# A change to a kernel

A Trainium2 kernel in Tile for eight cores. Each change is traced through the code before it is run; then its result is given, and at the end why.

## The inputs

From the reference program:

~~~python
kernel_name = 'mk_decoder_postln_d1_seqx_r4_0f1b91'
~~~

The reference program's inputs, by name, type and shape, before any split over the cores:

~~~text
x: bfloat16 [16, 256, 512]
ctx_2048: bfloat16 [16, 256, 512]
L0_attn_Wq: bfloat16 [512, 2048]
L0_attn_bq: bfloat16 [2048]
L0_attn_Wk: bfloat16 [512, 512]
L0_attn_bk: bfloat16 [512]
L0_attn_Wv: bfloat16 [512, 512]
L0_attn_bv: bfloat16 [512]
L0_attn_Wo: bfloat16 [2048, 512]
L0_attn_bo: bfloat16 [512]
L0_xattn_w: bfloat16 [512]
L0_xattn_u: bfloat16 [512]
L0_ffn_W: bfloat16 [512, 512]
L0_ffn_bias: bfloat16 [512]
L0_ffn_rw1: bfloat16 [64, 512]
L0_ffn_rb1: bfloat16 [64]
L0_ffn_rw2: bfloat16 [32, 64]
L0_ffn_rb2: bfloat16 [32]
L0_ffn_A: bfloat16 [16, 16, 512]
L0_ffn_B: bfloat16 [16, 512, 16]
L0_ffn_gates: bfloat16 [16]
~~~

## The kernel

This version passes the check below.

~~~python
import numpy as np
import ml_dtypes
import concourse.bass as bass
from concourse import mybir
from concourse.kernels.custom_comms.mesh import tile_mesh_allgather_device
BF = mybir.dt.bfloat16
F = mybir.dt.float32
U32 = mybir.dt.uint32
A = mybir.ActivationFunctionType
OP = mybir.AluOpType
RG = [list(range(8))]
SH = ("core_a", "core_b", "hbm")
H, HKV, D, G = 16, 4, 128, 4
SCALE = 0.25
EPS = 1e-5
def input_shard_spec():
    return {"x": (SH, None, None), "ctx_2048": (SH, None, None)}
def _consts():
    d = np.arange(128)
    eye = np.eye(128)
    rot = np.zeros((128, 128))
    rot[d[0::2], d[1::2]] = -1.0
    rot[d[1::2], d[0::2]] = 1.0
    theta = 1.0 / 10000.0 ** (np.arange(0, 128, 2, dtype=np.float64) / 128)
    ang = np.arange(256)[None, :] * np.repeat(theta, 2)[:, None]
    sgn = np.where(d % 2 == 0, -1.0, 1.0)[:, None]
    e0 = np.zeros((128, 128))
    e0[0, :] = 1.0
    iota = np.broadcast_to(np.repeat(np.arange(16), 16)[None, :], (128, 256))
    return np.concatenate([eye, rot.T, e0, np.cos(ang), np.sin(ang), sgn * np.sin(ang), iota],
                          axis=1).astype(ml_dtypes.bfloat16)
def kernel(tc, ins, outs):
    nc = tc.nc
    V, S, T, P, SY = nc.vector, nc.scalar, nc.tensor, nc.gpsimd, nc.sync
    with tc.sbuf_pool(name="cst", bufs=1) as cs, tc.sbuf_pool(name="wk", bufs=2) as wk, \
            tc.sbuf_pool(name="act", bufs=3) as ac, \
            tc.psum_pool(name="mm", bufs=3) as pm, tc.psum_pool(name="po", bufs=3) as po, \
            tc.psum_pool(name="tp", bufs=2) as tpp:
        S.preload_act_table_set("natural_log_exp_and_others")
        cst = cs.tile([128, 1408], BF, name="cst")
        xT = cs.tile([128, 4, 512], BF, tag="sC", name="xT")
        SY.dma_start_transpose(out=xT[:], in_=ins["x"][:].flatten_outer_dims())
        wk_s = cs.tile([128, 4, 512], BF, tag="sA", name="wk_s")
        SY.dma_start(out=wk_s[:], in_=ins["L0_attn_Wk"][:].rearrange("(n p) c -> p n c", p=128))
        vec = cs.tile([32, 128], BF, name="vec")
        V.memset(vec[:], 0.0)
        S.dma_start(out=vec[0:16, :], in_=ins["L0_attn_bq"][:].rearrange("(h d) -> h d", d=128))
        S.dma_start(out=vec[16:20, :], in_=ins["L0_attn_bk"][:].rearrange("(h d) -> h d", d=128))
        SY.dma_start(out=cst[:], in_=nc.inline_tensor(_consts(), name="tables")[:])
        S.dma_start(out=vec[20:24, :], in_=ins["L0_xattn_w"][:].rearrange("(h d) -> h d", d=128))
        S.dma_start(out=vec[24:28, :], in_=ins["L0_xattn_u"][:].rearrange("(h d) -> h d", d=128))
        S.dma_start(out=vec[28:29, 0:64], in_=ins["L0_ffn_rb1"][:].unsqueeze(0))
        wv_s = cs.tile([128, 4, 512], BF, tag="sB", name="wv_s")
        SY.dma_start(out=wv_s[:], in_=ins["L0_attn_Wv"][:].rearrange("(n p) c -> p n c", p=128))
        rowb = cs.tile([128, 3, 512], BF, name="rowb")
        P.memset(rowb[:], 0.0)
        for i, n in enumerate(("L0_attn_bv", "L0_attn_bo", "L0_ffn_bias")):
            S.dma_start(out=rowb[0:1, i, :], in_=ins[n][:].unsqueeze(0))
        wq_s = cs.tile([128, 4, 4, 512], BF, tag="bA", name="wq_s")
        for g in range(4):
            SY.dma_start(out=wq_s[:, g], in_=ins["L0_attn_Wq"][:, g * 512:(g + 1) * 512].rearrange("(n p) c -> p n c", p=128))
        wo_s = cs.tile([128, 16, 512], BF, tag="bB", name="wo_s")
        for q in range(2):
            SY.dma_start(out=wo_s[:, q * 8:(q + 1) * 8, :], in_=ins["L0_attn_Wo"][q * 1024:(q + 1) * 1024, :].rearrange("(n p) c -> p n c", p=128))
        xn = cs.tile([128, 4, 512], BF, name="xn")
        SY.dma_start(out=xn[:], in_=ins["x"][:].flatten_outer_dims().rearrange("(n p) c -> p n c", p=128))
        vT = cs.tile([128, 4, 512], BF, name="vT")
        SY.dma_start_transpose(out=vT[:], in_=ins["ctx_2048"][:].flatten_outer_dims())
        wT = cs.tile([128, 4, 512], BF, name="wT")
        SY.dma_start_transpose(out=wT[:], in_=ins["L0_ffn_W"][:])
        aT = cs.tile([128, 4, 256], BF, name="aT")
        SY.dma_start_transpose(out=aT[:], in_=ins["L0_ffn_A"][:].flatten_outer_dims())
        r1T = cs.tile([128, 4, 64], BF, name="r1T")
        SY.dma_start_transpose(out=r1T[:], in_=ins["L0_ffn_rw1"][:])
        bsb = cs.tile([128, 16, 4, 16], BF, name="bsb")
        SY.dma_start(out=bsb[:], in_=ins["L0_ffn_B"][:].rearrange("e (p j) r -> p e j r", j=4))
        rw2 = cs.tile([32, 64], BF, name="rw2")
        SY.dma_start(out=rw2[:], in_=ins["L0_ffn_rw2"][:])
        rg = cs.tile([128, 2, 16], BF, name="rg")
        SY.dma_start(out=rg[64:65, 0, :], in_=ins["L0_ffn_rb2"][0:16].unsqueeze(0))
        SY.dma_start(out=rg[64:65, 1, :], in_=ins["L0_ffn_gates"][:].unsqueeze(0))
        eye, rotT, e0 = (cst[:, i * 128:(i + 1) * 128] for i in range(3))
        cosb, sinb, sgnb = (cst[:, 384 + 256 * i:640 + 256 * i] for i in range(3))
        iota = cst[:, 1152:1408]
        def rep(tab, n):
            return tab.unsqueeze(1).to_broadcast([128, n, 256])
        def mm(shape=(128, 512), dt=F):
            return pm.tile(list(shape), dt, tag="mm", name="mm")
        epst = cs.tile([128, 1], F, name="epst")
        V.memset(epst[:], EPS)
        vp = tpp.tile([128, 32], BF, tag="tp", name="vp")
        T.transpose(vp[:], vec[:], eye[0:32, 0:32])
        vc = cs.tile([128, 32], F, name="vc")
        V.tensor_copy(out=vc[:], in_=vp[:])
        cn = cs.tile([128, 4], F, name="cn")
        V.tensor_tensor(out=cn[:], in0=vc[:, 20:24], in1=vc[:, 24:28], op=OP.add)
        V.tensor_scalar(out=cn[:], in0=cn[:], scalar1=-1.0, scalar2=None, op0=OP.mult)
        kr = cs.tile([128, 4, 512], BF, name="kr")
        kcs = {}
        def kproj(j):
            p = mm()
            for c in range(4):
                T.matmul(p[:], lhsT=wk_s[:, c, j * 128:(j + 1) * 128], rhs=xT[:, c, :], start=(c == 0), stop=(c == 3))
            kb = ac.tile([128, 2, 256], BF, tag="kb", name="kb", bufs=2)
            S.activation(out=kb[:], in_=p[:].rearrange("p (b t) -> p b t", b=2), func=A.Identity, bias=vc[:, 16 + j:17 + j])
            kc = ac.tile([128, 2, 256], BF, tag="kc", name="kc", bufs=3)
            ks = ac.tile([128, 2, 256], BF, tag="ks", name="ks", bufs=3)
            V.tensor_tensor(out=kc[:], in0=kb[:], in1=rep(cosb, 2), op=OP.mult)
            V.tensor_tensor(out=ks[:], in0=kb[:], in1=rep(sinb, 2), op=OP.mult)
            kcs[j] = kc, ks
        def krope(j):
            kc, ks = kcs[j]
            p1 = mm()
            T.matmul(p1[:], lhsT=eye, rhs=kc[:].rearrange("p b t -> p (b t)"), start=True, stop=False)
            T.matmul(p1[:], lhsT=rotT, rhs=ks[:].rearrange("p b t -> p (b t)"), start=False, stop=True)
            V.tensor_copy(out=kr[:, j, :], in_=p1[:])
        va = cs.tile([128, 4, 4, 130], BF, name="va")
        P.memset(va[:, :, :, 128:130], 1.0)
        def vproj(tt):
            p = mm()
            for c in range(4):
                T.matmul(p[:], lhsT=xT[:, c, tt * 128:(tt + 1) * 128], rhs=wv_s[:, c, :], start=(c == 0), stop=False)
            T.matmul(p[:], lhsT=e0, rhs=rowb[:, 0, :], start=False, stop=True)
            S.activation(out=va[:, tt, :, 0:128], in_=p[:].rearrange("p (j d) -> p j d", j=4), func=A.Copy)
        bp = cs.tile([128, 2, 128, 4], BF, name="bp")
        r2 = cs.tile([128, 16], BF, name="r2")
        hs = [cs.tile([128, 128], BF, name=f"hs{k}") for k in range(2)]
        def prep_ffn():
            for hf in range(2):
                tp = tpp.tile([128, 4, 128], BF, tag="tp", name="tpB")
                for o4 in range(4):
                    src = wk.tile([128, 128], BF, tag="bsrc", name="bsrc")
                    P.tensor_copy(out=src[:].rearrange("p (e r) -> p e r", r=16), in_=bsb[:, hf * 8:(hf + 1) * 8, o4, :])
                    T.transpose(tp[:, o4, :], src[:], eye)
                V.tensor_copy(out=bp[:, hf].rearrange("p a j -> p j a"), in_=tp[:])
            tp = tpp.tile([64, 32], BF, tag="tp", name="tpR")
            T.transpose(tp[:], rw2[:], eye[0:32, 0:32])
            P.memset(r2[64:128, :], 0.0)
            V.tensor_copy(out=r2[0:64, :], in_=tp[:, 0:16])
            V.tensor_tensor(out=r2[64:65, :], in0=rg[64:65, 0, :], in1=rg[64:65, 1, :], op=OP.add)
            for k in range(2):
                P.memset(hs[k][64:128, :], 0.0)
                P.memset(hs[k][64:65, :], 1.0)
        qr = [cs.tile([128, 4, 4, 256], BF, name=f"qr{b}") for b in range(2)]
        def qproj(b, g):
            qb = ac.tile([128, 4, 256], BF, tag="qb", name="qb")
            qw = ac.tile([128, 4, 256], BF, tag="qw", name="qw")
            for jp in range(2):
                p = mm((128, 2, 256))
                for jj in range(2):
                    j = jp * 2 + jj
                    for c in range(4):
                        T.matmul(p[:, jj, :], lhsT=wq_s[:, g, c, j * 128:(j + 1) * 128], rhs=xT[:, c, b * 256:(b + 1) * 256],
                                 start=(c == 0), stop=(c == 3))
                    S.activation(out=qb[:, j, :], in_=p[:, jj, :], func=A.Identity, bias=vc[:, g * 4 + j:g * 4 + j + 1])
            S.dma_start(out=qw[0:128:2], in_=qb[1:128:2])
            S.dma_start(out=qw[1:128:2], in_=qb[0:128:2])
            V.tensor_tensor(out=qr[b][:, g], in0=qb[:], in1=rep(cosb, 4), op=OP.mult)
            for jp in range(2):
                P.tensor_tensor(out=qw[:, jp * 2:jp * 2 + 2], in0=qw[:, jp * 2:jp * 2 + 2], in1=rep(sgnb, 2), op=OP.mult)
            V.tensor_tensor(out=qr[b][:, g], in0=qr[b][:, g], in1=qw[:], op=OP.add)
        on = [cs.tile([128, 4, 4, 128], BF, name=f"on{tt}") for tt in range(4)]
        rl = cs.tile([128, 2, 4, 2, 4], F, name="rl")
        def attn(b, g):
            P0 = ac.tile([128, 4, 256], BF, tag="P0", name="P0", bufs=2)
            P1 = ac.tile([128, 4, 128], BF, tag="P1", name="P1", bufs=2)
            q = qr[b][:, g]
            s0 = b * 256
            for jp in range(2):
                p = mm((128, 2, 256))
                for jj in range(2):
                    T.matmul(p[:, jj], lhsT=kr[:, jp * 2 + jj, s0:s0 + 128], rhs=q[:, jp * 2 + jj, :], start=True, stop=True)
                S.activation(out=P0[:, jp * 2:jp * 2 + 2, :], in_=p[:], func=A.Exp, scale=SCALE)
            P.affine_select(out=P0[:, :, 0:128], in_=P0[:, :, 0:128], pattern=[[0, 4], [1, 128]], compare_op=OP.is_ge, fill=0.0, base=0, channel_multiplier=-1)
            p = mm((128, 4, 128))
            for j in range(4):
                T.matmul(p[:, j], lhsT=kr[:, j, s0 + 128:s0 + 256], rhs=q[:, j, 128:256], start=True, stop=True)
            S.activation(out=P1[:], in_=p[:], func=A.Exp, scale=SCALE)
            P.affine_select(out=P1[:], in_=P1[:], pattern=[[0, 4], [1, 128]], compare_op=OP.is_ge, fill=0.0, base=0, channel_multiplier=-1)
            for th in range(2):
                for jp in range(2):
                    o = po.tile([128, 2, 256], F, tag="o", name="o")
                    for jj in range(2):
                        j = jp * 2 + jj
                        T.matmul(o[:, jj, 0:129], lhsT=P0[:, j, th * 128:(th + 1) * 128], rhs=va[:, b * 2, j, 0:129], start=True, stop=(th == 0))
                        if th == 1:
                            T.matmul(o[:, jj, 0:129], lhsT=P1[:, j, :], rhs=va[:, b * 2 + 1, j, 0:129], start=False, stop=True)
                    r = rl[:, b, g, th, jp * 2:jp * 2 + 2]
                    V.reciprocal(r, o[:, :, 128])
                    V.tensor_tensor(out=on[b * 2 + th][:, g, jp * 2:jp * 2 + 2, :], in0=o[:, :, 0:128],
                                    in1=r.unsqueeze(2).to_broadcast([128, 2, 128]), op=OP.mult)
        def ln(ps, out, fast=False):
            st = wk.tile([128, 6], F, tag="st", name="st")
            mv = wk.tile([128, 2], F, tag="mv", name="mv")
            V.bn_stats(out=st[:], in_=ps)
            V.bn_aggr(out=mv[:], in_=st[:])
            lv = wk.tile([128, 1], F, tag="lv", name="lv")
            S.activation(out=lv[:], in_=mv[:, 1:2], func=A.Ln, bias=epst[:])
            rs = wk.tile([128, 1], F, tag="rs", name="rs")
            S.activation(out=rs[:], in_=lv[:], func=A.Exp, scale=-0.5)
            if fast:
                V.tensor_scalar(out=out, in0=ps, scalar1=mv[:, 0:1], scalar2=rs[:], op0=OP.subtract, op1=OP.mult)
            else:
                nm = wk.tile([128, 1], F, tag="nm", name="nm")
                V.scalar_tensor_tensor(out=nm[:], in0=mv[:, 0:1], scalar=-1.0, in1=rs[:], op0=OP.mult, op1=OP.mult)
                S.activation(out=out, in_=ps, func=A.Identity, scale=rs[:], bias=nm[:])
        x1a = cs.tile([128, 4, 512], BF, tag="sA", name="x1a")
        x1 = [x1a[:, tt, :] for tt in range(4)]
        x1Ta = cs.tile([128, 4, 4, 128], BF, tag="sC", name="x1Ta")
        x1T = [x1Ta[:, tt] for tt in range(4)]
        def attn_out(tt):
            oT = wk.tile([128, 16, 128], BF, tag="oT", name="oT")
            p = mm()
            T.matmul(p[:], lhsT=eye, rhs=xn[:, tt, :], start=True, stop=False)
            T.matmul(p[:], lhsT=e0, rhs=rowb[:, 1, :], start=False, stop=False)
            for q in range(2):
                tp = tpp.tile([128, 8, 128], BF, tag="tp", name="tpo")
                for i in range(8):
                    h = q * 8 + i
                    T.transpose(tp[:, i, :], on[tt][:, h // 4, h % 4, :], eye)
                if q == 0:
                    V.tensor_copy(out=oT[:, 0:8, :], in_=tp[:])
                else:
                    S.activation(out=oT[:, 8:16, :], in_=tp[:], func=A.Copy)
            for h in range(16):
                T.matmul(p[:], lhsT=oT[:, h, :], rhs=wo_s[:, h, :], start=False, stop=(h == 15))
            ln(p[:], x1[tt][:], fast=(tt == 3))
            tp = tpp.tile([128, 4, 128], BF, tag="tp", name="tpx")
            for c in range(4):
                T.transpose(tp[:, c, :], x1[tt][:, c * 128:(c + 1) * 128], eye)
            V.tensor_copy(out=x1T[tt][:], in_=tp[:])
        prev = {}
        x2a = cs.tile([128, 4, 512], BF, tag="sB", name="x2a")
        x2 = [x2a[:, tt, :] for tt in range(4)]
        x2T = [cs.tile([128, 4, 128], BF, name=f"x2T_{tt}") for tt in range(4)]
        def wkv(tt):
            b, th = tt // 2, tt % 2
            o_ = wk.tile([128, 4, 129], F, tag="ob", name="ob")
            p_ = wk.tile([128, 4, 129], BF, tag="pb", name="pb")
            q_ = wk.tile([128, 4, 129], BF, tag="qbs", name="qbs")
            a2 = wk.tile([128, 4, 129], F, tag="a2", name="a2")
            e2 = wk.tile([128, 4, 129], BF, tag="e2", name="e2")
            ev = wk.tile([128, 4, 129], BF, tag="ev", name="ev")
            P.memset(a2[:, :, 0:1], 0.0)
            for t_, init, pv in zip((o_, ev, e2), (-1e38, 0.0, 0.0), prev.get(b, (None,) * 3)):
                if th == 0:
                    P.memset(t_[:, :, 0:1], init)
                else:
                    P.tensor_copy(out=t_[:, :, 0:1], in_=pv[:, :, 128:129])
            prev[b] = (o_, p_, q_)
            k = x1T[tt]
            v = vT[:, :, tt * 128:(tt + 1) * 128]
            dl = wk.tile([128, 4, 128], F, tag="dl", name="dl")
            gg = wk.tile([128, 4, 128], F, tag="gg", name="gg")
            ff = wk.tile([128, 4, 128], BF, tag="ff", name="ff")
            t1 = wk.tile([128, 4, 128], BF, tag="t1", name="t1")
            t2 = wk.tile([128, 4, 128], BF, tag="t2", name="t2")
            lt = wk.tile([128, 4, 128], F, tag="lt", name="lt")
            rc = wk.tile([128, 4, 128], BF, tag="rc", name="rc")
            y = wk.tile([128, 4, 128], BF, tag="y", name="y")
            nh = 2
            w_ = 4 // nh
            for hh in range(nh):
                cc = slice(hh * w_, (hh + 1) * w_)
                for c in range(hh * w_, (hh + 1) * w_):
                    V.tensor_tensor_scan(out=o_[:, c, 1:129], data0=k[:, c, :], data1=vc[:, 20 + c:21 + c].to_broadcast([128, 128]),
                                         initial=o_[:, c, 0:1], op0=OP.max, op1=OP.add)
                V.tensor_tensor(out=dl[:, cc], in0=k[:, cc], in1=o_[:, cc, 0:128], op=OP.subtract)
                S.activation(out=a2[:, cc, 1:129], in_=dl[:, cc], func=A.Exp, scale=-1.0)
                V.tensor_scalar(out=gg[:, cc], in0=dl[:, cc], scalar1=0.0, scalar2=None, op0=OP.min)
                S.activation(out=e2[:, cc, 1:129], in_=gg[:, cc], func=A.Exp)
                for c in range(hh * w_, (hh + 1) * w_):
                    S.activation(out=ff[:, c, :], in_=dl[:, c, :], func=A.Exp, scale=-1.0, bias=cn[:, c:c + 1])
            for hh in range(nh):
                cc = slice(hh * w_, (hh + 1) * w_)
                def flat(t_):
                    return t_[:, cc].rearrange("p c t -> p (c t)")
                V.tensor_scalar(out=a2[:, cc, 1:129], in0=a2[:, cc, 1:129], scalar1=1.0, scalar2=None, op0=OP.min)
                V.tensor_tensor_scan(out=flat(q_), data0=flat(a2), data1=flat(e2), initial=0.0, op0=OP.mult, op1=OP.add)
                V.tensor_scalar(out=ff[:, cc], in0=ff[:, cc], scalar1=1e13, scalar2=None, op0=OP.min)
                V.tensor_tensor(out=t2[:, cc], in0=ff[:, cc], in1=q_[:, cc, 0:128], op=OP.mult)
                S.activation(out=lt[:, cc], in_=t2[:, cc], func=A.Ln, bias=1.0)
                S.activation(out=rc[:, cc], in_=lt[:, cc], func=A.Exp, scale=-1.0)
                V.tensor_tensor(out=ev[:, cc, 1:129], in0=e2[:, cc, 1:129], in1=v[:, cc], op=OP.mult)
                V.tensor_tensor_scan(out=flat(p_), data0=flat(a2), data1=flat(ev), initial=0.0, op0=OP.mult, op1=OP.add)
                V.tensor_tensor(out=t1[:, cc], in0=ff[:, cc], in1=p_[:, cc, 0:128], op=OP.mult)
                V.tensor_tensor(out=t1[:, cc], in0=t1[:, cc], in1=v[:, cc], op=OP.add)
            for hh in range(nh):
                cc = slice(hh * w_, (hh + 1) * w_)
                V.tensor_tensor(out=y[:, cc], in0=t1[:, cc], in1=rc[:, cc], op=OP.mult)
            p = mm()
            T.matmul(p[:], lhsT=eye, rhs=x1[tt][:], start=True, stop=False)
            for c in range(4):
                T.matmul(p[:, c * 128:(c + 1) * 128], lhsT=y[:, c, :], rhs=eye, start=False, stop=(c == 3))
            ln(p[:], x2[tt][:], fast=(tt == 3))
            tp = tpp.tile([128, 4, 128], BF, tag="tp", name="tpy")
            for c in range(4):
                T.transpose(tp[:, c, :], x2[tt][:, c * 128:(c + 1) * 128], eye)
            V.tensor_copy(out=x2T[tt][:], in_=tp[:])
        o_dram = outs[0][:].rearrange("(r b) (h q) c -> b h q r c", b=2, h=2)
        evs = [None]
        def ffn(tt):
            xk = x2T[tt]
            ph = mm((64, 128))
            for c in range(4):
                T.matmul(ph[:], lhsT=r1T[:, c, :], rhs=xk[:, c, :], start=(c == 0), stop=(c == 3))
            hb = wk.tile([64, 128], F, tag="hb", name="hb")
            hm = wk.tile([64, 128], F, tag="hm", name="hm")
            V.tensor_scalar(out=hm[:], in0=ph[:], scalar1=vc[0:64, 28:29], scalar2=-40.0, op0=OP.add, op1=OP.max)
            V.tensor_scalar(out=hb[:], in0=ph[:], scalar1=vc[0:64, 28:29], scalar2=None, op0=OP.add)
            S.activation(out=hm[:], in_=hm[:], func=A.Exp, scale=-1.0)
            S.activation(out=hm[:], in_=hm[:], func=A.Ln, bias=1.0)
            S.activation(out=hm[:], in_=hm[:], func=A.Exp, scale=-1.0)
            hv = hs[tt % 2]
            V.tensor_tensor(out=hv[0:64, :], in0=hb[:], in1=hm[:], op=OP.mult)
            pl = mm((128, 16))
            T.matmul(pl[:], lhsT=hv[:], rhs=r2[:], start=True, stop=True)
            m8 = wk.tile([128, 8], F, tag="m8", name="m8")
            i8 = wk.tile([128, 8], U32, tag="i8", name="i8")
            V.max(out=m8[:], in_=pl[:])
            sw = wk.tile([128, 4], F, tag="sw", name="sw")
            S.activation(out=sw[:, 2:3], in_=m8[:, 0:1], func=A.Exp, scale=-1.0, bias=m8[:, 1:2])
            S.activation(out=sw[:, 3:4], in_=sw[:, 2:3], func=A.Ln, bias=1.0)
            S.activation(out=sw[:, 0:1], in_=sw[:, 3:4], func=A.Exp, scale=-1.0)
            V.max_index(out=i8[:], in_max=m8[:], in_values=pl[:])
            fi = wk.tile([128, 2], F, tag="fi", name="fi")
            V.tensor_copy(out=fi[:], in_=i8[:, 0:2])
            V.tensor_tensor(out=sw[:, 1:2], in0=sw[:, 0:1], in1=sw[:, 2:3], op=OP.mult)
            pb_ = mm()
            for c in range(4):
                T.matmul(pb_[:], lhsT=xk[:, c, :], rhs=wT[:, c, :], start=(c == 0), stop=False)
            T.matmul(pb_[:], lhsT=eye, rhs=x2[tt][:], start=False, stop=False)
            T.matmul(pb_[:], lhsT=e0, rhs=rowb[:, 2, :], start=False, stop=False)
            pa = mm((128, 2, 128))
            for hf in range(2):
                for c in range(4):
                    T.matmul(pa[:, hf, :], lhsT=aT[:, c, hf * 128:(hf + 1) * 128], rhs=xk[:, c, :], start=(c == 0), stop=(c == 3))
            xa = wk.tile([128, 2, 128], BF, tag="xa", name="xa")
            S.activation(out=xa[:], in_=pa[:], func=A.Copy)
            c0 = wk.tile([128, 256], BF, tag="c0", name="c0")
            c1 = wk.tile([128, 256], BF, tag="c1", name="c1")
            V.tensor_scalar(out=c0[:], in0=iota, scalar1=fi[:, 0:1], scalar2=sw[:, 0:1], op0=OP.is_equal, op1=OP.mult)
            V.tensor_scalar(out=c1[:], in0=iota, scalar1=fi[:, 1:2], scalar2=sw[:, 1:2], op0=OP.is_equal, op1=OP.mult)
            pc = mm((128, 2, 128))
            for hf in range(2):
                T.matmul(pc[:, hf, :], lhsT=c0[:, hf * 128:(hf + 1) * 128], rhs=eye, start=True, stop=False)
                T.matmul(pc[:, hf, :], lhsT=c1[:, hf * 128:(hf + 1) * 128], rhs=eye, start=False, stop=True)
            wx = wk.tile([128, 2, 128], BF, tag="wx", name="wx")
            V.tensor_tensor(out=wx[:], in0=xa[:], in1=pc[:], op=OP.mult)
            for hf in range(2):
                T.matmul(pb_[:], lhsT=wx[:, hf, :], rhs=bp[:, hf].rearrange("p a j -> p (a j)"), start=False, stop=(hf == 1))
            mine = cs.tile([128, 512], BF, name=f"mine{tt}")
            if tt % 2 == 0:
                evs[0] = cs.tile([128, 2, 8, 512], BF, tag="bA" if tt == 0 else "bB", name=f"every{tt}")
            every = evs[0][:, tt % 2]
            ln(pb_[:], mine[:], fast=(tt == 3))
            tile_mesh_allgather_device(tc, every, mine[:], "R p f -> S p R f", replica_groups=RG)
            SY.dma_start(out=o_dram[tt // 2, tt % 2], in_=every)
        for j in range(4):
            kproj(j)
            if j >= 2:
                krope(j - 2)
        for tt in range(2):
            vproj(tt)
            krope(tt + 2)
        qproj(0, 0)
        vproj(2)
        vproj(3)
        qproj(0, 1)
        attn(0, 0)
        qproj(0, 2)
        attn(0, 1)
        qproj(0, 3)
        attn(0, 2)
        qproj(1, 0)
        attn(0, 3)
        attn_out(0)
        qproj(1, 1)
        attn_out(1)
        attn(1, 0)
        wkv(0)
        qproj(1, 2)
        attn(1, 1)
        qproj(1, 3)
        attn(1, 2)
        prep_ffn()
        wkv(1)
        attn(1, 3)
        attn_out(2)
        ffn(0)
        attn_out(3)
        wkv(2)
        ffn(1)
        wkv(3)
        ffn(2)
        ffn(3)
~~~

## The check

Each version is built for the chip and then run in the instruction-level simulator with its race detector on. The run must end, and the outputs must be finite and agree with the reference within bounds. A version can fail by a data race, a semaphore race, a deadlock, NaN or inf, wrong values, a read of memory that it has not written, or a refusal by the build. The simulator fills memory that was never written with NaN and refuses most reads of bytes that still belong to an earlier tile. Tile gives a tile its slot at its first write; tiles of one tag take their slots in the order in which the code first writes them, while other ready work may be reordered; a deadlock over slots is found when the kernel is built.

## Change 1, to the kernel above

~~~diff
--- before.py
+++ after.py
@@ -34,58 +34,78 @@
     V, S, T, P, SY = nc.vector, nc.scalar, nc.tensor, nc.gpsimd, nc.sync
     with tc.sbuf_pool(name="cst", bufs=1) as cs, tc.sbuf_pool(name="wk", bufs=2) as wk, \
             tc.sbuf_pool(name="act", bufs=3) as ac, \
-            tc.psum_pool(name="mm", bufs=3) as pm, tc.psum_pool(name="po", bufs=3) as po, \
-            tc.psum_pool(name="tp", bufs=2) as tpp:
+            tc.psum_pool(name="mm", bufs=3) as pm, tc.psum_pool(name="po", bufs=2) as po, \
+            tc.psum_pool(name="tp", bufs=2) as tpp, tc.psum_pool(name="ch", bufs=1) as pch:
         S.preload_act_table_set("natural_log_exp_and_others")
-        cst = cs.tile([128, 1408], BF, name="cst")
-        xT = cs.tile([128, 4, 512], BF, tag="sC", name="xT")
+        warm = cs.tile([128, 512], BF, name="warm")
+        V.memset(warm[:], 0.0)
+        csa = cs.tile([128, 384], BF, name="csa")
+        csb = cs.tile([128, 1024], BF, name="csb")
+        tabs = nc.inline_tensor(_consts(), name="tables")
+        xT = cs.tile([128, 4, 512], BF, name="xT")
         SY.dma_start_transpose(out=xT[:], in_=ins["x"][:].flatten_outer_dims())
         wk_s = cs.tile([128, 4, 512], BF, tag="sA", name="wk_s")
         SY.dma_start(out=wk_s[:], in_=ins["L0_attn_Wk"][:].rearrange("(n p) c -> p n c", p=128))
+        SY.dma_start(out=csa[:], in_=tabs[:, 0:384])
         vec = cs.tile([32, 128], BF, name="vec")
-        V.memset(vec[:], 0.0)
-        S.dma_start(out=vec[0:16, :], in_=ins["L0_attn_bq"][:].rearrange("(h d) -> h d", d=128))
-        S.dma_start(out=vec[16:20, :], in_=ins["L0_attn_bk"][:].rearrange("(h d) -> h d", d=128))
-        SY.dma_start(out=cst[:], in_=nc.inline_tensor(_consts(), name="tables")[:])
-        S.dma_start(out=vec[20:24, :], in_=ins["L0_xattn_w"][:].rearrange("(h d) -> h d", d=128))
-        S.dma_start(out=vec[24:28, :], in_=ins["L0_xattn_u"][:].rearrange("(h d) -> h d", d=128))
-        S.dma_start(out=vec[28:29, 0:64], in_=ins["L0_ffn_rb1"][:].unsqueeze(0))
+        P.memset(vec[:], 0.0)
+        P.dma_start(out=vec[16:20, :], in_=ins["L0_attn_bk"][:].rearrange("(h d) -> h d", d=128))
+        P.dma_start(out=vec[0:16, :], in_=ins["L0_attn_bq"][:].rearrange("(h d) -> h d", d=128))
+        P.dma_start(out=vec[20:24, :], in_=ins["L0_xattn_w"][:].rearrange("(h d) -> h d", d=128))
+        P.dma_start(out=vec[24:28, :], in_=ins["L0_xattn_u"][:].rearrange("(h d) -> h d", d=128))
+        P.dma_start(out=vec[28:29, 0:64], in_=ins["L0_ffn_rb1"][:].unsqueeze(0))
+        SY.dma_start(out=csb[:], in_=tabs[:, 384:1408])
         wv_s = cs.tile([128, 4, 512], BF, tag="sB", name="wv_s")
         SY.dma_start(out=wv_s[:], in_=ins["L0_attn_Wv"][:].rearrange("(n p) c -> p n c", p=128))
         rowb = cs.tile([128, 3, 512], BF, name="rowb")
-        P.memset(rowb[:], 0.0)
+        V.memset(rowb[:], 0.0)
         for i, n in enumerate(("L0_attn_bv", "L0_attn_bo", "L0_ffn_bias")):
-            S.dma_start(out=rowb[0:1, i, :], in_=ins[n][:].unsqueeze(0))
+            P.dma_start(out=rowb[0:1, i, :], in_=ins[n][:].unsqueeze(0))
+        rw2 = cs.tile([32, 64], BF, name="rw2")
+        P.dma_start(out=rw2[:], in_=ins["L0_ffn_rw2"][:])
+        rg = cs.tile([128, 2, 16], BF, name="rg")
+        P.dma_start(out=rg[64:65, 0, :], in_=ins["L0_ffn_rb2"][0:16].unsqueeze(0))
+        P.dma_start(out=rg[64:65, 1, :], in_=ins["L0_ffn_gates"][:].unsqueeze(0))
         wq_s = cs.tile([128, 4, 4, 512], BF, tag="bA", name="wq_s")
         for g in range(4):
             SY.dma_start(out=wq_s[:, g], in_=ins["L0_attn_Wq"][:, g * 512:(g + 1) * 512].rearrange("(n p) c -> p n c", p=128))
         wo_s = cs.tile([128, 16, 512], BF, tag="bB", name="wo_s")
-        for q in range(2):
-            SY.dma_start(out=wo_s[:, q * 8:(q + 1) * 8, :], in_=ins["L0_attn_Wo"][q * 1024:(q + 1) * 1024, :].rearrange("(n p) c -> p n c", p=128))
         xn = cs.tile([128, 4, 512], BF, name="xn")
-        SY.dma_start(out=xn[:], in_=ins["x"][:].flatten_outer_dims().rearrange("(n p) c -> p n c", p=128))
         vT = cs.tile([128, 4, 512], BF, name="vT")
-        SY.dma_start_transpose(out=vT[:], in_=ins["ctx_2048"][:].flatten_outer_dims())
         wT = cs.tile([128, 4, 512], BF, name="wT")
-        SY.dma_start_transpose(out=wT[:], in_=ins["L0_ffn_W"][:])
         aT = cs.tile([128, 4, 256], BF, name="aT")
-        SY.dma_start_transpose(out=aT[:], in_=ins["L0_ffn_A"][:].flatten_outer_dims())
         r1T = cs.tile([128, 4, 64], BF, name="r1T")
-        SY.dma_start_transpose(out=r1T[:], in_=ins["L0_ffn_rw1"][:])
         bsb = cs.tile([128, 16, 4, 16], BF, name="bsb")
-        SY.dma_start(out=bsb[:], in_=ins["L0_ffn_B"][:].rearrange("e (p j) r -> p e j r", j=4))
-        rw2 = cs.tile([32, 64], BF, name="rw2")
-        SY.dma_start(out=rw2[:], in_=ins["L0_ffn_rw2"][:])
-        rg = cs.tile([128, 2, 16], BF, name="rg")
-        SY.dma_start(out=rg[64:65, 0, :], in_=ins["L0_ffn_rb2"][0:16].unsqueeze(0))
-        SY.dma_start(out=rg[64:65, 1, :], in_=ins["L0_ffn_gates"][:].unsqueeze(0))
-        eye, rotT, e0 = (cst[:, i * 128:(i + 1) * 128] for i in range(3))
-        cosb, sinb, sgnb = (cst[:, 384 + 256 * i:640 + 256 * i] for i in range(3))
-        iota = cst[:, 1152:1408]
+        def wo_load(q):
+            SY.dma_start(out=wo_s[:, q * 4:(q + 1) * 4, :], in_=ins["L0_attn_Wo"][q * 512:(q + 1) * 512, :].rearrange("(n p) c -> p n c", p=128))
+        def late_loads(k):
+            if k == 0:
+                wo_load(1)
+            elif k == 1:
+                wo_load(2)
+                wo_load(3)
+            elif k == 2:
+                SY.dma_start(out=xn[:], in_=ins["x"][:].flatten_outer_dims().rearrange("(n p) c -> p n c", p=128))
+                SY.dma_start_transpose(out=vT[:], in_=ins["ctx_2048"][:].flatten_outer_dims())
+            elif k == 3:
+                SY.dma_start_transpose(out=wT[:], in_=ins["L0_ffn_W"][:])
+                SY.dma_start_transpose(out=r1T[:], in_=ins["L0_ffn_rw1"][:])
+            elif k == 4:
+                SY.dma_start_transpose(out=aT[:], in_=ins["L0_ffn_A"][:].flatten_outer_dims())
+                SY.dma_start(out=bsb[:], in_=ins["L0_ffn_B"][:].rearrange("e (p j) r -> p e j r", j=4))
+        wo_load(0)
+        eye, rotT, e0 = (csa[:, i * 128:(i + 1) * 128] for i in range(3))
+        cosb, sinb, sgnb = (csb[:, 256 * i:256 * (i + 1)] for i in range(3))
+        iota = csb[:, 768:1024]
         def rep(tab, n):
             return tab.unsqueeze(1).to_broadcast([128, n, 256])
         def mm(shape=(128, 512), dt=F):
             return pm.tile(list(shape), dt, tag="mm", name="mm")
+        def ch(shape=(128, 512), dt=F):
+            return pch.tile(list(shape), dt, tag="ch", name="ch")
+        wp = mm()
+        for i in range(10):
+            T.matmul(wp[:], lhsT=warm[:, 0:128], rhs=warm[:], start=(i == 0), stop=(i == 9))
         epst = cs.tile([128, 1], F, name="epst")
         V.memset(epst[:], EPS)
         vp = tpp.tile([128, 32], BF, tag="tp", name="vp")
@@ -153,11 +173,16 @@
                         T.matmul(p[:, jj, :], lhsT=wq_s[:, g, c, j * 128:(j + 1) * 128], rhs=xT[:, c, b * 256:(b + 1) * 256],
                                  start=(c == 0), stop=(c == 3))
                     S.activation(out=qb[:, j, :], in_=p[:, jj, :], func=A.Identity, bias=vc[:, g * 4 + j:g * 4 + j + 1])
-            S.dma_start(out=qw[0:128:2], in_=qb[1:128:2])
-            S.dma_start(out=qw[1:128:2], in_=qb[0:128:2])
+            SY.dma_start(out=qw[0:128:2], in_=qb[1:128:2])
+            last = SY.dma_start(out=qw[1:128:2], in_=qb[0:128:2])
+            with tc.issue_after(last.ins):
+                late_loads(b * 4 + g)
             V.tensor_tensor(out=qr[b][:, g], in0=qb[:], in1=rep(cosb, 4), op=OP.mult)
-            for jp in range(2):
-                P.tensor_tensor(out=qw[:, jp * 2:jp * 2 + 2], in0=qw[:, jp * 2:jp * 2 + 2], in1=rep(sgnb, 2), op=OP.mult)
+            if b == 0:
+                V.tensor_tensor(out=qw[:], in0=qw[:], in1=rep(sgnb, 4), op=OP.mult)
+            else:
+                for jp in range(2):
+                    P.tensor_tensor(out=qw[:, jp * 2:jp * 2 + 2], in0=qw[:, jp * 2:jp * 2 + 2], in1=rep(sgnb, 2), op=OP.mult)
             V.tensor_tensor(out=qr[b][:, g], in0=qr[b][:, g], in1=qw[:], op=OP.add)
         on = [cs.tile([128, 4, 4, 128], BF, name=f"on{tt}") for tt in range(4)]
         rl = cs.tile([128, 2, 4, 2, 4], F, name="rl")
@@ -206,7 +231,7 @@
                 S.activation(out=out, in_=ps, func=A.Identity, scale=rs[:], bias=nm[:])
         x1a = cs.tile([128, 4, 512], BF, tag="sA", name="x1a")
         x1 = [x1a[:, tt, :] for tt in range(4)]
-        x1Ta = cs.tile([128, 4, 4, 128], BF, tag="sC", name="x1Ta")
+        x1Ta = cs.tile([128, 4, 4, 128], BF, name="x1Ta")
         x1T = [x1Ta[:, tt] for tt in range(4)]
         def attn_out(tt):
             oT = wk.tile([128, 16, 128], BF, tag="oT", name="oT")
@@ -288,7 +313,7 @@
             for hh in range(nh):
                 cc = slice(hh * w_, (hh + 1) * w_)
                 V.tensor_tensor(out=y[:, cc], in0=t1[:, cc], in1=rc[:, cc], op=OP.mult)
-            p = mm()
+            p = ch() if tt < 2 else mm()
             T.matmul(p[:], lhsT=eye, rhs=x1[tt][:], start=True, stop=False)
             for c in range(4):
                 T.matmul(p[:, c * 128:(c + 1) * 128], lhsT=y[:, c, :], rhs=eye, start=False, stop=(c == 3))
@@ -301,7 +326,8 @@
         evs = [None]
         def ffn(tt):
             xk = x2T[tt]
-            ph = mm((64, 128))
+            mc = ch if tt == 0 else mm
+            ph = mc((64, 128))
             for c in range(4):
                 T.matmul(ph[:], lhsT=r1T[:, c, :], rhs=xk[:, c, :], start=(c == 0), stop=(c == 3))
             hb = wk.tile([64, 128], F, tag="hb", name="hb")
@@ -313,7 +339,7 @@
             S.activation(out=hm[:], in_=hm[:], func=A.Exp, scale=-1.0)
             hv = hs[tt % 2]
             V.tensor_tensor(out=hv[0:64, :], in0=hb[:], in1=hm[:], op=OP.mult)
-            pl = mm((128, 16))
+            pl = mc((128, 16))
             T.matmul(pl[:], lhsT=hv[:], rhs=r2[:], start=True, stop=True)
             m8 = wk.tile([128, 8], F, tag="m8", name="m8")
             i8 = wk.tile([128, 8], U32, tag="i8", name="i8")
@@ -326,12 +352,16 @@
             fi = wk.tile([128, 2], F, tag="fi", name="fi")
             V.tensor_copy(out=fi[:], in_=i8[:, 0:2])
             V.tensor_tensor(out=sw[:, 1:2], in0=sw[:, 0:1], in1=sw[:, 2:3], op=OP.mult)
-            pb_ = mm()
-            for c in range(4):
-                T.matmul(pb_[:], lhsT=xk[:, c, :], rhs=wT[:, c, :], start=(c == 0), stop=False)
-            T.matmul(pb_[:], lhsT=eye, rhs=x2[tt][:], start=False, stop=False)
-            T.matmul(pb_[:], lhsT=e0, rhs=rowb[:, 2, :], start=False, stop=False)
-            pa = mm((128, 2, 128))
+            def base():
+                pb_ = mc()
+                for c in range(4):
+                    T.matmul(pb_[:], lhsT=xk[:, c, :], rhs=wT[:, c, :], start=(c == 0), stop=False)
+                T.matmul(pb_[:], lhsT=eye, rhs=x2[tt][:], start=False, stop=False)
+                T.matmul(pb_[:], lhsT=e0, rhs=rowb[:, 2, :], start=False, stop=False)
+                return pb_
+            if tt > 0:
+                pb_ = base()
+            pa = mc((128, 2, 128))
             for hf in range(2):
                 for c in range(4):
                     T.matmul(pa[:, hf, :], lhsT=aT[:, c, hf * 128:(hf + 1) * 128], rhs=xk[:, c, :], start=(c == 0), stop=(c == 3))
@@ -341,12 +371,14 @@
             c1 = wk.tile([128, 256], BF, tag="c1", name="c1")
             V.tensor_scalar(out=c0[:], in0=iota, scalar1=fi[:, 0:1], scalar2=sw[:, 0:1], op0=OP.is_equal, op1=OP.mult)
             V.tensor_scalar(out=c1[:], in0=iota, scalar1=fi[:, 1:2], scalar2=sw[:, 1:2], op0=OP.is_equal, op1=OP.mult)
-            pc = mm((128, 2, 128))
+            pc = mc((128, 2, 128))
             for hf in range(2):
                 T.matmul(pc[:, hf, :], lhsT=c0[:, hf * 128:(hf + 1) * 128], rhs=eye, start=True, stop=False)
                 T.matmul(pc[:, hf, :], lhsT=c1[:, hf * 128:(hf + 1) * 128], rhs=eye, start=False, stop=True)
             wx = wk.tile([128, 2, 128], BF, tag="wx", name="wx")
             V.tensor_tensor(out=wx[:], in0=xa[:], in1=pc[:], op=OP.mult)
+            if tt == 0:
+                pb_ = base()
             for hf in range(2):
                 T.matmul(pb_[:], lhsT=wx[:, hf, :], rhs=bp[:, hf].rearrange("p a j -> p (a j)"), start=False, stop=(hf == 1))
             mine = cs.tile([128, 512], BF, name=f"mine{tt}")
@@ -367,30 +399,30 @@
         vproj(2)
         vproj(3)
         qproj(0, 1)
+        qproj(0, 2)
         attn(0, 0)
-        qproj(0, 2)
+        qproj(0, 3)
         attn(0, 1)
-        qproj(0, 3)
+        qproj(1, 0)
         attn(0, 2)
-        qproj(1, 0)
+        qproj(1, 1)
         attn(0, 3)
         attn_out(0)
-        qproj(1, 1)
+        qproj(1, 2)
         attn_out(1)
         attn(1, 0)
-        wkv(0)
-        qproj(1, 2)
+        qproj(1, 3)
         attn(1, 1)
-        qproj(1, 3)
         attn(1, 2)
-        prep_ffn()
-        wkv(1)
         attn(1, 3)
         attn_out(2)
+        attn_out(3)
+        prep_ffn()
+        wkv(0)
+        wkv(1)
         ffn(0)
-        attn_out(3)
         wkv(2)
+        wkv(3)
         ffn(1)
-        wkv(3)
         ffn(2)
         ffn(3)
~~~

### Trace

1. The diff, hunk by hunk.
- Pools: `po` goes from 3 to 2 buffers, and a new PSUM pool `ch` has 1.
- `warm` is added, with a memset. `cst` splits into `csa` [128,384] and `csb` [128,1024]. `xT` loses tag `sC`.
- The loads of `vec`, `rowb`, `rw2` and `rg` move to the gpsimd queue. The `vec` memset moves to gpsimd and the `rowb` memset to vector.
- The loads of `wo_s`, `xn`, `vT`, `wT`, `r1T`, `aT` and `bsb` move into `wo_load` and `late_loads(k)`. Ten warm-up matmuls write `wp`.
- `qproj`: the swap DMAs move to sync, `issue_after` is added, and the sine multiply goes to vector for b=0.
- `x1Ta` loses tag `sC`.
- `wkv(0)`, `wkv(1)` and `ffn(0)` use `ch`. The base matmuls go into `base()`.
- The call order changes.

2. PSUM space. The pools hold 3+2+2+1 = 8 banks, where the old ones held 3+3+2 = 8. The largest `ch` tile is 512 fp32, or 2 KiB. The Trainium skill's PSUM page gives 8 banks of 2 KiB, so this fits exactly.

3. SBUF space. Growth is `warm` 1024 B plus a separate 4096 B for `x1Ta`, while `csa`+`csb` = 768+2048 equals the old 2816.
- `cs`: `warm`, `csa`, `csb`, `xT`, `sA`, `vec`, `sB`, `rowb` give 19456. `rw2`, `rg` and `bA`, `bB` bring 52416. `xn`, `vT`, `wT`, `aT`, `r1T`, `bsb` bring 69312. Small tiles, `kr`, `va`, `bp`, `r2`, `hs` bring 80352. `qr` and `on` bring 113120. `rl`, `x1Ta`, `x2T`, `mine` bring about 125664.
- `wk`: about 27232 per buffer, times 2 is 54464.
- `act`: 2048+3072+3072+6144+6144+4096+2048 = 26624.
- The total is near 206752 B against about 212992 B (the skill's SBUF page, about 208 KiB usable). About 6 KB remains; no printed line allocates more.

4. Tables. `csb[:, 256*i:256*(i+1)]` puts cos at 0, sin at 256 and signed sin at 512, with `iota` at 768:1024. The source slice 384:1408 starts at the old 384, and the old iota start 1152 minus 384 is 768. Each view names the same data. `csa` columns 0, 128 and 256 are eye, rot and e0, so the renaming closes.

5. Loads on gpsimd. Is any a cast or a transpose? The sources filled the same BF tiles through non-casting sync or scalar queues before, and none transposes. `P.memset(vec[:])` precedes the five row DMAs in the trace; Tile orders those writes. Rows 29–31 and the unused columns of row 28 are zero from the memset. The `rowb` memset precedes its three row DMAs likewise. `rg` row 64 is written by both DMAs before `prep_ffn` reads it.

6. Warm-up. `warm` is written whole before the matmuls. `wp` gets one group, i=0 starting and i=9 stopping, [128,128] by [128,512], one bank. It has no reader, so its release hangs on the last matmul. `kproj` then takes the remaining slots and this one in turn.

7. Late loads: is each traced before its first reader? `wo_load(0)` is outright, k=0 loads block 1, and k=1 loads blocks 2 and 3; with 4 heads per block of 512 rows this covers heads 0–15. `qproj(0,1)` precedes `attn_out(0)`. k=2 (`xn`, `vT`) precedes `attn_out(0)` and `wkv(0)`. k=3 (`wT`, `r1T`) precedes `ffn(0)`. k=4 comes at `qproj(1,0)`, before `prep_ffn` reads `bsb` and `ffn` reads `aT`. k=5 to 7 match no branch, leaving an empty block. Nothing is read unwritten.

8. `issue_after(last.ins)`. Could the edge make a cycle on the sync queue? `last` waits on `qb`, made from matmuls of `wq_s`, whose four loads are traced earlier and do not depend on `last`. The late loads follow it, and neither `qb` nor `qw` needs any late-loaded tile. The edges point backward, so there is no cycle. Whether the returned object carries `.ins` is not printed.

9. Transposes. All `dma_start_transpose` calls stay on sync, one stream. The skill's DMA page warns of two transposing streams and of transposes beside remote writes; the first does not arise, and Tile serializes transposes against collectives and remote sends.

10. `qproj` arithmetic. The even and odd partitions of `qw` come from opposite rows of `qb`, as before. `rep(sgnb, 4)` has shape [128,4,256], matching `qw`. The in-place multiply has identical ranges. `qw` is wholly written by the two DMAs first, and Tile makes the vector read wait on both. For b=1 the gpsimd halves stay.

11. Slots of `ch`, one buffer. First writes in order: `wkv(0)` p, `wkv(1)` p, then `ffn(0)` `ph`, `pl`, `pa`, `pc`, `pb_`. Does any need a later one while live? p(0) ends with `ln`. `ph` ends with `hm` and `hb`, which feed `pl`. `pl` ends with `max_index`. `pa` ends with the copy to `xa`, and `pc` with `wx`. Only then does `base()` write `pb_`, so moving it after `wx` is what avoids two live tiles. The chain runs forward without a cycle.

12. Sums in `pb_`. For tt=0 `base()` starts the group with c=0, and the `wx` matmuls add with start=False. The same terms are summed. For tt>0 `mm` holds `pb_`, `pa` and `pc` at most, three slots. `pa` and `pc` finish each half before the next half's start.

13. `po` with 2 buffers. Each `o` is finished by the reciprocal and the multiply, which need no later `o`; the third takes the first's slot after its reads.

14. Reused tags under the new order. `sA`: `x1a` follows `kproj(3)`. `sB`: `x2a` in `wkv(0)` follows `vproj(3)`. `bA`: `every0` in `ffn(0)` follows `qproj(1,3)`. `bB`: `every2` in `ffn(2)` follows `attn_out(3)`. With `sC` gone, `x1Ta` no longer waits on `xT`, still read by later `qproj` calls.

15. State in `wkv`. The calls run 0, 1, 2, 3. `wkv(1)` reads the carried `o_`, `p_`, `q_` of `wkv(0)` from the other of two buffers, `wkv(2)` takes the first again, and `wkv(3)` reads `wkv(2)`. No carried tile is evicted before its copy. `prep_ffn` stands before `ffn(0)`, so `bp`, `r2` and `hs` are filled.

16. Weighing. The riskiest access is `ch` with one slot across five tiles of `ffn(0)`, closed by `if tt == 0: pb_ = base()` standing after the `wx` multiply. The SBUF margin of about 6 KB and the `.ins` attribute are small residual risks. No fault follows from the printed lines, so the forecast is a pass.

Verdict before the run: it passes the check (chance of passing: 86 in 100).

### Result

The version passed the check.

## Why change 1 passed

A near version deadlocked:

~~~text
concourse.bass_interp.DeadlockException: Deadlock detected!
Tile ch_1322 (needed by I-1323, InstMatmult from kernel.py::363) is waiting for a slot of tag 'ch' (without tag= or offset=, a tile's tag is its name) of pool 'ch' (bufs=1); all of that tag's slots are held by ch_1315.
Tile mm_1556 (needed by I-1557, InstMatmult from kernel.py::363) is waiting for a slot of tag 'mm' (without tag= or offset=, a tile's tag is its name) of pool 'mm' (bufs=3); all of that tag's slots are held by mm_1423, mm_1502, mm_1549.
If the tiles on a line above must be live at the same time, raise bufs= for their tag or give some of them another tag.
[cut]
~~~

From that version to this one:

~~~diff
--- before.py
+++ after.py
@@ -353,9 +353,13 @@
             V.tensor_copy(out=fi[:], in_=i8[:, 0:2])
             V.tensor_tensor(out=sw[:, 1:2], in0=sw[:, 0:1], in1=sw[:, 2:3], op=OP.mult)
-            pb_ = mc()
-            for c in range(4):
-                T.matmul(pb_[:], lhsT=xk[:, c, :], rhs=wT[:, c, :], start=(c == 0), stop=False)
-            T.matmul(pb_[:], lhsT=eye, rhs=x2[tt][:], start=False, stop=False)
-            T.matmul(pb_[:], lhsT=e0, rhs=rowb[:, 2, :], start=False, stop=False)
+            def base():
+                pb_ = mc()
+                for c in range(4):
+                    T.matmul(pb_[:], lhsT=xk[:, c, :], rhs=wT[:, c, :], start=(c == 0), stop=False)
+                T.matmul(pb_[:], lhsT=eye, rhs=x2[tt][:], start=False, stop=False)
+                T.matmul(pb_[:], lhsT=e0, rhs=rowb[:, 2, :], start=False, stop=False)
+                return pb_
+            if tt > 0:
+                pb_ = base()
             pa = mc((128, 2, 128))
             for hf in range(2):
@@ -374,4 +378,6 @@
             wx = wk.tile([128, 2, 128], BF, tag="wx", name="wx")
             V.tensor_tensor(out=wx[:], in0=xa[:], in1=pc[:], op=OP.mult)
+            if tt == 0:
+                pb_ = base()
             for hf in range(2):
                 T.matmul(pb_[:], lhsT=wx[:, hf, :], rhs=bp[:, hf].rearrange("p a j -> p (a j)"), start=False, stop=(hf == 1))
~~~

The easiest place to break is `ffn(0)`. There `mc` is `ch`, and pool `ch` has `bufs=1`, so `ph`, `pl`, `pa`, `pc` and `pb_` share one slot.

`pb_` is the long-lived tile: its group opens with `start=(c == 0)` and closes only after the `wx` matmuls. Those need `wx`, which needs `xa` from `pa`, and `pc`. If `pb_` is first written before `pa`, then `pa` waits for the slot, and `pb_` cannot release it before `pa` is done.

The near version did that: `pb_ = mc()` stood ahead of `pa = mc((128, 2, 128))` for every `tt`. Its message has a `ch` tile needed by an `InstMatmult` waiting while `ch_1315` holds the only slot; by the diff's numbering, line 363 of that version is the `pa` matmul, so this is `pa` behind `pb_`. The `mm` line, with three slots held, is likely work piled up behind it.

In this version `if tt == 0:` and `pb_ = base()` follow the `wx` multiply, so each `ch` tile has had its last reader before the next one's first write. For `tt > 0`, `pb_` keeps its early place, where `mm` has three slots.

The rule comes from the message and the stated slot behaviour: a tile takes its slot at its first write, in code order within a tag, so a tile that must outlive a later one needs another slot.

On a chip. No chip run of this version is shown, and a pass in the simulator leaves that open.

The trace in hindsight. Step 11 decided it: it asked whether any `ch` tile is needed while an earlier one is live, and found `base()` after `wx` to be the answer. The near run confirms this.

Step 3 is off: "about 27232 per buffer". With each tile padded to 32 bytes, as the same step's `cs` sum does, the `wk` tiles come to 27360, so 54720 for two and 207008 in all, against 206752. About 5,800 bytes remain below about 212,800, and the conclusion stands.

Step 8 left open whether `last` carries `.ins`; the build and the pass settle that, and the space doubt of step 16.

To carry over. When matmul tiles are moved to a pool with one buffer, list the tiles of the tag by first write and check that no accumulator stays open while a later tile of the tag feeds its closing matmul.
